# A change to a kernel

A Trainium2 kernel in raw Bass. Each change is traced through the code before it is run; then its result is given, and at the end why.

## The inputs

From the reference program:

~~~python
kernel_name = 'mk_conv_attn_hybrid_d2_conv_nchw128_r2_78ef41'
_drawn_inputs = setup_inputs
def setup_inputs(seed: int=0):
    np.random.seed(seed)
    _w = jnp.asarray
    def _rec_inputs():
        import jax
        import jax.numpy as jnp
        _gk = jax.random.key(seed)
        x = -0.0005207 + 1.001 * jax.random.normal(jax.random.fold_in(_gk, 1), (4, 64, 32, 32), jnp.float32)
        return x
    x = _rec_inputs()
    def _L0_conv_setup():
        import jax, jax.numpy as jnp
        import numpy as np
        B, C, H, W = (4, 64, 32, 32)
        MEDIA_C = 32
        key = jax.random.key(seed)
        ks = jax.random.split(key, 5)
        return {'x': jax.random.normal(ks[0], (B, C, H, W), dtype=jnp.float32), 'wq': jax.random.normal(ks[1], (MEDIA_C, C), dtype=jnp.float32) * (1.0 / np.sqrt(C)), 'wk': jax.random.normal(ks[2], (MEDIA_C, C), dtype=jnp.float32) * (1.0 / np.sqrt(C)), 'wv': jax.random.normal(ks[3], (MEDIA_C, C), dtype=jnp.float32) * (1.0 / np.sqrt(C)), 'wo': jax.random.normal(ks[4], (C, MEDIA_C), dtype=jnp.float32) * (1.0 / np.sqrt(MEDIA_C))}
    _L0_conv_all = _L0_conv_setup()
    _L0_conv_in = {k: v for k, v in _L0_conv_all.items() if k in ('wq', 'wk', 'wv', 'wo')}
    del _L0_conv_all
    def _L1_attn_setup():
        import jax, jax.numpy as jnp
        import numpy as np
        key = jax.random.key(seed)
        inputs = jax.random.normal(key, (4, 2048, 64), dtype=jnp.float32)
        return {'inputs': inputs}
    _L1_attn_all = _L1_attn_setup()
    _L1_attn_in = {k: v for k, v in _L1_attn_all.items() if k in ()}
    del _L1_attn_all
    def _L1_ffn_setup():
        import jax, jax.numpy as jnp
        import numpy as np
        B, N, D, C, E, K = (8, 4096, 64, 64, 8, 2)
        key = jax.random.key(seed)
        k0, k1, k2 = jax.random.split(key, 3)
        x = jax.random.normal(k0, (B, N, D), dtype=jnp.float32)
        router_w = jax.random.normal(k1, (D, E), dtype=jnp.float32) * 0.05
        router_b = jnp.zeros((E,), dtype=jnp.float32)
        expert_w = jax.random.normal(k2, (E, D, C), dtype=jnp.float32) * (1.0 / np.sqrt(D))
        expert_b = jnp.zeros((E, C), dtype=jnp.float32)
        return {'x': x, 'router_w': router_w, 'router_b': router_b, 'expert_w': expert_w, 'expert_b': expert_b}
    _L1_ffn_all = _L1_ffn_setup()
    _L1_ffn_in = {k: v for k, v in _L1_ffn_all.items() if k in ('router_w', 'router_b', 'expert_w', 'expert_b')}
    del _L1_ffn_all
    return {'x': x, 'L0_conv_wq': _L0_conv_in['wq'], 'L0_conv_wk': _L0_conv_in['wk'], 'L0_conv_wv': _L0_conv_in['wv'], 'L0_conv_wo': _L0_conv_in['wo'], 'L1_ffn_router_w': _L1_ffn_in['router_w'], 'L1_ffn_router_b': _L1_ffn_in['router_b'], 'L1_ffn_expert_w': _L1_ffn_in['expert_w'], 'L1_ffn_expert_b': _L1_ffn_in['expert_b']}
def setup_inputs(seed=0):
    import zlib
    import numpy as np
    out = dict(_drawn_inputs(seed))
    spreads = {'L1_ffn_router_b': (0.0, 0.1), 'L1_ffn_expert_b': (0.0, 0.274)}
    factors = {}
    for name, (base, spread) in spreads.items():
        noise = np.random.default_rng([zlib.crc32(name.encode()), seed]).standard_normal(out[name].shape)
        drawn = base * np.exp(spread * noise) if base else spread * noise
        out[name] = jnp.asarray(drawn.astype(out[name].dtype))
    for name, factor in factors.items():
        out[name] = (out[name] * factor).astype(out[name].dtype)
    return out
~~~

## The kernel

This version passes the check below. Parts that the changes do not touch are left out, as marked.

~~~python
from contextlib import ExitStack
import concourse.bass as bass
from concourse import mybir
ALU = mybir.AluOpType
ACT = mybir.ActivationFunctionType
AX = mybir.AxisListType
F32 = mybir.dt.float32
F32R = mybir.dt.float32r
F16 = mybir.dt.float16
P = 128
B, C, N, M, E = 4, 64, 1024, 32, 8
CHUNK = 512
T = N // P
EPS = 1e-5
ONE = M
ROW = 3 * M
ROOT_C = float(C) ** 0.5
SHIFT = float(C) / 2
RING = 3
DEEP = 4
# ... lines 21 to 25 left out
HEAD = [("w3", 0), ("q", 0), ("k", 0), ("vx", 0)] + per_tile("mx", 0) + [("q", 1), ("k", 1), ("mr", 0)]
FIRST = [("st0", 0), ("st1", 0), ("mx0", 1), ("st2", 0), ("mx1", 1), ("st3", 0), ("mx2", 1), ("mx3", 1), ("st4", 0),
         ("mx4", 1), ("st5", 0), ("mx5", 1), ("st6", 0), ("mx6", 1), ("st7", 0), ("mx7", 1), ("vx", 1), ("mr", 1),
         ("po", 0)]
SECOND = [("st0", 1), ("st1", 1), ("st2", 1), ("q", 2), ("st3", 1), ("k", 2), ("st4", 1), ("vx", 2), ("st5", 1),
          ("uT", 0), ("st6", 1), ("st7", 1)]
THIRD = [("s0", 0), ("s1", 0), ("po", 1), ("mx0", 2), ("s2", 0), ("mx1", 2), ("s3", 0), ("mx2", 2), ("s4", 0),
         ("mx3", 2), ("s5", 0), ("q", 3), ("uT", 1), ("mx4", 2), ("s6", 0), ("k", 3), ("mx5", 2), ("s7", 0),
         ("mx6", 2), ("mx7", 2), ("vx", 3), ("mr", 2)]
FOURTH = [(f"st{j}", 2) for j in range(6)] + [("wT", 0), ("st6", 2), ("st7", 2), ("rt", 0)]
FIFTH = [("s0", 1), ("s1", 1), ("po", 2), ("mx0", 3), ("s2", 1), ("mx1", 3), ("s3", 1), ("mx2", 3), ("e0", 0),
         ("s4", 1), ("mx3", 3), ("s5", 1), ("uT", 2), ("e1", 0), ("mx4", 3), ("s6", 1), ("mx5", 3), ("e2", 0),
         ("s7", 1), ("mx6", 3), ("mx7", 3), ("e3", 0), ("mr", 3)]
SIXTH = [("st0", 3), ("st1", 3), ("st2", 3), ("st3", 3), ("yT", 0), ("st4", 3), ("st5", 3), ("wT", 1), ("st6", 3),
         ("st7", 3), ("rt", 1)]
SEVENTH = [("s0", 2), ("s1", 2), ("po", 3), ("s2", 2), ("s3", 2), ("e0", 1), ("s4", 2), ("e1", 1), ("s5", 2),
           ("uT", 3), ("e2", 1), ("s6", 2), ("e3", 1), ("s7", 2)]
EIGHTH = [("s0", 3), ("s1", 3), ("s2", 3), ("s3", 3), ("yT", 1), ("s4", 3), ("s5", 3), ("wT", 2), ("s6", 3),
          ("rt", 2), ("s7", 3)]
TAIL = [("e0", 2), ("e1", 2), ("wT", 3), ("e2", 2), ("rt", 3), ("e3", 2), ("e0", 3), ("e1", 3), ("yT", 2),
        ("e2", 3), ("e3", 3)]
ORDER = HEAD + FIRST + SECOND + THIRD + FOURTH + FIFTH + SIXTH + SEVENTH + EIGHTH + TAIL
PLACE = {use: (n % RING, n) for n, use in enumerate(ORDER)}
def chunk(h):
    return slice(h * CHUNK, (h + 1) * CHUNK)
def col(tile):
    return (tile % 2) * CHUNK + (tile // 2) * P
def build(nc, x, wq, wk, wv, wo, rw, rb, ew, eb, out):
    ctx = ExitStack()
    with ctx:
        def sb(name, shape, dt=F32):
            return ctx.enter_context(nc.sbuf_tensor(name, shape, dt))
        def sem(name):
            return ctx.enter_context(nc.semaphore(name))
        def two(name, shape, dt=F32):
            return [sb(f"{name}_{n}", shape, dt) for n in range(2)]
        ident = sb("ident", [P, P])
        ident_h = sb("ident_h", [P, P], F16)
        ident_r = sb("ident_r", [P, P], F32R)
        filler = sb("filler", [P, CHUNK], F16)
        minus_half = sb("minus_half", [P, T])
        shift = sb("shift", [P, 1])
        ramp = sb("ramp", [P, T, E])
        w3 = sb("w3", [ROW, 2, C])
# ... lines 70 to 77 stand in the diff
        e2 = sb("e2", [P, E * C], F32R)
        r_in = sb("r_in", [P, E])
        r12 = sb("r12", [P, 2, E], F32R)
        rb_all = sb("rb_all", [P, E])
        eb_in = sb("eb_in", [T * E, C])
        eb_blk = sb("eb_blk", [T * E, T, C])
        tile_mask = sb("tile_mask", [T * E, T])
        xin = sb("xin", [P, B, N])
        xst = sb("xst", [P, N], F32R)
        qst = two("qst", [P, N], F32R)
        kst = two("kst", [P, N], F32R)
        val = two("val", [P, T, C])
        xt = two("xt", [P, T, C])
        tok1 = two("tok1", [P, T, C])
        u = two("u", [P, T, C])
        zst = two("zst", [P, N], F16)
        zsw = two("zsw", [P, N], F16)
        rsum2 = two("rsum2", [P, T])
        tok2 = two("tok2", [P, T, C])
        wst = two("wst", [P, N], F32R)
# ... lines 98 to 104 stand in the diff
        rinv1 = sb("rinv1", [P, T])
        tdiv = sb("tdiv", [P, T, C])
        stats1 = sb("stats1", [P, T, 6])
        sm1 = sb("sm1", [P, 7, T])
        cen1 = sb("cen1", [P, T, C])
        uhl = sb("uhl", [P, T, 3, C], F16)
        rinv2 = sb("rinv2", [P, T])
        att2 = sb("att2", [P, CHUNK])
# ... lines 113 to 134 left out
        ring = ctx.enter_context(nc.psum_tensor("ring", [P, RING, 2, CHUNK], F32))
        acc1 = ctx.enter_context(nc.psum_tensor("acc1", [P, CHUNK], F32))
        acc2 = ctx.enter_context(nc.psum_tensor("acc2", [P, CHUNK], F32))
        sum2 = [acc2, acc2, acc2, acc1]
        gates_at = [acc1, acc1, acc2, acc2]
        s_fill = sem("ring_filled")
        s_const = sem("const_ready")
        s_filler = sem("filler_ready")
        s_pool = sem("pool_step")
# ... lines 144 to 148 left out
        s_wr1 = sem("weights_rounded")
        s_wts = sem("weights_split")
        s_woT = sem("wo_turned")
        s_wblk = sem("wo_blk_ready")
        s_er = sem("experts_rounded")
        s_es = sem("experts_split")
        s_xr = sem("x_rounded")
        s_xs = sem("x_split")
        s_qr = sem("q_rounded")
        s_kr = sem("k_rounded")
# ... lines 159 to 164 stand in the diff
        s_mrow = sem("maxrow_ready")
        s_p1 = sem("probs1_ready")
        s_av1 = sem("agg_summed")
        s_agg = sem("agg_ready")
        s_po = sem("projection_read")
        s_t1 = sem("tok1_step")
        s_tk1 = sem("tok1_ready")
        s_ln1 = sem("ln1_step")
# ... lines 173 to 180 left out
        s_z = sem("z_ready")
# ... lines 182 to 206 left out
        s_prod = sem("prods_ready")
        s_half = sem("prods_used")
        s_tree = sem("tree_step")
        s_tail = sem("last_experts_summed")
        s_tail_v = sem("last_experts_summed_v")
        s_yT = sem("last_y_turned")
        s_y = sem("y_ready")
# ... lines 214 to 221 stand in the diff
            family, at = {"mx": s_mx, "st": s_p1, "s": s_p2, "e": s_prod}[name[:-1]], int(name[-1])
            return family, (T // 2 if name[0] == "e" else T) * b + at + 1
        def filled(engine, name, b):
            buf, n = PLACE[(name, b)]
            engine.wait_ge(s_fill, n + 1)
            return ring[:, buf]
        def flat(buf):
            return buf.rearrange("p a n -> p (a n)")
# ... lines 230 to 240 left out
        def _(sp):
# ... lines 242 to 245 left out
            for n, w in enumerate((wq, wk, wv)):
                sp.dma_start(w3[n * M:(n + 1) * M, :, :], w.unsqueeze(1).to_broadcast([M, 2, C])).then_inc(s_w3, 16)
            sp.wait_ge(s_const, 1)
# ... lines 249 to 254 left out
            sp.dma_start(rb_all[:, :], rb.rearrange("(a e) -> a e", a=1).to_broadcast([P, E])).then_inc(s_ew, 16)
# ... lines 256 to 265 left out
            for half_sum in range(2):
                sp.wait_ge(s_ob, B + half_sum)
                lo, hi = half_sum * CHUNK // 2, (half_sum + 1) * CHUNK // 2
                for h in range(2):
                    sp.dma_start(flat_out[b * C:(b + 1) * C, h * CHUNK + lo:h * CHUNK + hi],
                                 ob[b % 2][h * C:(h + 1) * C, lo:hi]).then_inc(s_out[b % 2], 16)
            sp.wait_ge(s_out[0], 2 * 32)
            sp.wait_ge(s_out[1], 3 * 32)
        @block.gpsimd
        def _(pool):
            pool.memset(wo4[:, :, :], 0.0).then_inc(s_const, 1)
            pool.memset(ident[:, :], 0.0).then_inc(s_pool, 1)
# ... lines 278 to 291 stand in the diff
            for home in range(2):
                pool.memset(gate[home][:, T:2 * T, :], 0.0)
            for e in range(E):
                pool.memset(ramp[:, :, e:e + 1], float(E - e))
            pool.memset(tile_mask[:, :], 1.0).then_inc(s_pool, 1)
            pool.wait_ge(s_pool, 5)
            pool.affine_select(out=tile_mask[:, :], in_=tile_mask[:, :], compare_op=ALU.is_ge, fill=0.0, base=0,
                               pattern=[[-E, T]], channel_multiplier=1).then_inc(s_pool, 1)
            pool.wait_ge(s_pool, 6)
            pool.affine_select(out=tile_mask[:, :], in_=tile_mask[:, :], compare_op=ALU.is_ge, fill=0.0, base=E - 1,
                               pattern=[[E, T]], channel_multiplier=-1).then_inc(s_const, 1)
# ... lines 303 to 306 left out
            def split_x(b):
                pool.wait_ge(s_xr, b + 2)
                first = xst[C:P, :]
                pool.tensor_tensor(first, xin[C:P, b, :], first.bitcast(F32), ALU.subtract).then_inc(s_xs, 1)
                pool.wait_ge(s_xs, b + 2)
            def sum_pair(b, g):
                pool.wait_ge(s_prod, (T // 2) * b + g + 1)
                p = prod[:, g]
                pool.tensor_tensor(half[:, :, :, :], p[:, 0:E // 2], p[:, E // 2:E], ALU.add).then_inc(s_half, 1)
                pool.wait_ge(s_half, (T // 2) * b + g + 1)
                pool.tensor_tensor(quart[:, :, :, :], half[:, 0:E // 4], half[:, E // 4:E // 2], ALU.add).then_inc(s_tree, 1)
                pool.wait_ge(s_tree, ((T // 2) * b + g) * 2 + 1)
                pool.tensor_tensor(ysum[:, 2 * g:2 * g + 2, :], quart[:, 0], quart[:, 1], ALU.add).then_inc(s_tree, 1)
                pool.wait_ge(s_tree, ((T // 2) * b + g) * 2 + 2)
            def residual(b):
                pool.tensor_tensor(yres[:, :, :], ysum[:, :, :], tok2[b % 2][:, :, :], ALU.add).then_inc(s_pool, 1)
                pool.wait_ge(s_pool, 7 + b)
# ... lines 324 to 326 left out
                pool.tensor_tensor(y[:, :, :], yres[:, :, :], ybias[:, :, :], ALU.add).then_inc(s_y, 1)
# ... lines 328 to 331 left out
            pool.wait_ge(s_const, 5)
# ... lines 333 to 347 left out
            for n, g in enumerate(ON_POOL):
                pool.wait_ge(s_prod, (T // 2) * (B - 1) + g + 1)
                pool.tensor_tensor(half[:, :, :, :], prod[:, g, 0:E // 2], prod[:, g, E // 2:E], ALU.add).then_inc(s_half, 1)
                pool.wait_ge(s_half, before_half + n + 1)
                pool.tensor_tensor(quart[:, :, :, :], half[:, 0:E // 4], half[:, E // 4:E // 2], ALU.add).then_inc(s_tree, 1)
                pool.wait_ge(s_tree, before_tree + n + 1)
                pool.tensor_tensor(ysum[:, 2 * g:2 * g + 2, :], quart[:, 0], quart[:, 1], ALU.add).then_inc(s_tail, 1)
                pool.wait_ge(s_tail, n + 1)
        @block.tensor
        def _(pe):
            taken = iter(range(len(ORDER)))
            def take(name, b):
                buf, n = PLACE[(name, b)]
# ... lines 361 to 366 stand in the diff
                buf = take(name, b)
                if b:
                    pe.wait_ge(s_xs, b + 2)
                for h in range(2):
                    if b == 0 and which == 0:
                        pe.wait_ge(s_xs, h + 1)
                    rows = xst[:, h * CHUNK:(h + 1) * CHUNK]
                    pe.matmul(buf[0:ROW, h, :], w1[:, which].rearrange("p r m -> p (r m)"), rows, start=True, stop=False)
                    mm = pe.matmul(buf[0:ROW, h, :], w2[:, which].rearrange("p r m -> p (r m)"), rows, start=False, stop=True)
                    if b == 0 and h == 0:
                        mm.then_inc(s_qk0, 1)
                mm.then_inc(s_fill, 1)
            def project_v(b):
# ... lines 380 to 388 stand in the diff
                if tile == 0:
                    pe.wait_ge(s_qs, b + 2)
                    pe.wait_ge(s_ks, b + 2)
                home = b % 2
                for h in range(2):
                    mm = pe.matmul(buf[:, h, :], kst[home][0:ROW, col(tile):col(tile) + P],
                                   qst[home][0:ROW, h * CHUNK:(h + 1) * CHUNK], start=True, stop=True)
                mm.then_inc(s_fill, 1)
# ... lines 397 to 414 stand in the diff
                for h in range(2):
                    mm = pe.matmul(acc[h * C:(h + 1) * C, :], stationary[:, j, :], prob[:, j % DEEP, h * CHUNK:(h + 1) * CHUNK],
                                   start=(j == 0), stop=(j == T - 1))
# ... lines 418 to 423 stand in the diff
                    pe.wait_ge(s_gbs, 1)
                weigh(acc1, val[b % 2], prob1, j, s_p1, s_av1, b)
            def weigh2(b, j):
                if j == 0 and b == 0:
                    pe.wait_ge(s_wblk, 2)
                if j == 0 and b in (1, 2):
                    pe.wait_ge(s_oT, b)
# ... lines 431 to 439 left out
            def project_out(b):
                buf = take("po", b)
# ... lines 442 to 444 left out
                for t in range(4):
                    o = (t % 2) * 2 * (C + 1)
                    mm = pe.matmul(buf[:, t // 2, o:o + 2 * (C + 1)], agg[:, t * P:(t + 1) * P],
                                   wo_blk[:, :, :].rearrange("p h c -> p (h c)"), start=True, stop=True)
                mm.then_inc(s_fill, 1)
            def u_transposed(b):
                buf = take("uT", b)
                pe.wait_ge(s_uh, b + 1)
                pe.wait_ge(s_u, b + 1)
                for which in (1, 0):
                    for tile in range(T):
                        c = col(tile)
                        mm = pe.transpose(buf[:, which, :].bitcast(F16)[:, c:c + P],
                                          uhl[:, tile, which:which + 2, :].rearrange("p a c -> p (a c)"), ident_h[:, :])
                    if which:
                        mm.then_inc(s_uT, 1)
                mm.then_inc(s_fill, 1)
            def scores2(b, j):
                buf = take(f"s{j}", b)
                if j == 0:
                    pe.wait_ge(s_z, 2 * (b + 1))
                straight, swapped = zst[b % 2], zsw[b % 2]
                z = straight[:, col(j):col(j) + P]
                for h in range(2):
                    pe.matmul(buf[:, h, :], z, straight[:, h * CHUNK:(h + 1) * CHUNK], start=True, stop=False)
                    mm = pe.matmul(buf[:, h, :], z, swapped[:, h * CHUNK:(h + 1) * CHUNK], start=False, stop=True)
                mm.then_inc(s_fill, 1)
            def y_transposed(b):
# ... lines 473 to 475 left out
                for t in range(4):
                    mm = pe.transpose(buf[:, 0, t * P:(t + 1) * P], y_flat[:, t * P:(t + 1) * P], ident[:, :])
                mm.then_inc(s_fill, 1)
            def att2_transposed(b):
                pe.wait_ge(s_att2, b + 1)
                for t in range(4):
                    mm = pe.transpose(sum2[b][:, t * P:(t + 1) * P], att2[:, t * P:(t + 1) * P], ident[:, :])
                mm.then_inc(s_o, 1)
            def w_transposed(b):
                buf = take("wT", b)
                for h in range(2):
                    pe.wait_ge(s_w, 2 * b + h + 1)
                    for tile in range(h, T, 2):
                        c = col(tile)
                        mm = pe.transpose(flat(buf)[:, c:c + P], wdup[:, tile].rearrange("p a c -> p (a c)"), ident[:, :])
                    mm.then_inc(s_fill if h else s_wT, 1)
            def route(b):
# ... lines 493 to 496 left out
                for tile in range(T):
                    toks = wst[b % 2][:, col(tile):col(tile) + P]
                    mm = pe.matmul(buf[:, 0, tile * 2 * E:(tile + 1) * 2 * E], toks, r12[:, :, :].rearrange("p a e -> p (a e)"),
                                   start=True, stop=True)
                mm.then_inc(s_fill, 1)
            def experts(b, g):
                buf = take(f"e{g}", b)
                for h in range(2):
                    toks = wst[b % 2][:, col(2 * g + h):col(2 * g + h) + P]
                    pe.matmul(buf[:, h, :], toks, e1[:, :], start=True, stop=False)
                    mm = pe.matmul(buf[:, h, :], toks, e2[:, :], start=False, stop=True)
                mm.then_inc(s_fill, 1)
            def gates_transposed(b):
# ... lines 510 to 514 left out
                pe.transpose(gates_at[b][:, 0:P], gate[b % 2][:, :, :].rearrange("p t e -> p (t e)"), ident[:, :]).then_inc(s_gT, 1)
# ... lines 516 to 519 left out
            def keep_clock(n, bank=acc1):
                for _ in range(n):
# ... lines 522 to 524 left out
            buf = take("w3", 0)
            pe.wait_ge(s_const, 2)
            pe.wait_ge(s_w3, 3 * 16)
            pe.transpose(buf[:, 0, 0:ROW], w3[:, :, :].rearrange("p a c -> p (a c)"), ident[0:ROW, 0:ROW]).then_inc(s_fill, 1)
            keep_clock(2)
            pe.wait_ge(s_wts, 3)
# ... lines 531 to 533 left out
            for tile in range(T):
                max_scores(0, tile)
                if tile >= RING - 1:
                    keep_clock(2)
            pe.wait_ge(s_wol, 2 * 16)
            pe.transpose(acc2[:, 0:C], wo4[:, :, :].rearrange("p a m -> p (a m)"), ident[0:C, 0:C]).then_inc(s_woT, 1)
# ... lines 540 to 542 left out
            max_row(0)
# ... lines 544 to 565 left out
            max_row(1)
# ... lines 567 to 608 left out
            for b in (2, 3):
# ... lines 610 to 639 left out
                max_row(b)
# ... lines 641 to 713 left out
            for t in SUM_ORDER:
                part_sum = (acc1, acc2)[t // 2][:, t % 2 * P:(t % 2 + 1) * P]
                pe.matmul(part_sum, tok2[(B - 1) % 2][:, 2 * t:2 * t + 2, :].rearrange("p h c -> p (h c)"), ident[:, :],
# ... lines 717 to 719 left out
                if t in ON_POOL or t == ON_VECTOR:
# ... lines 721 to 724 left out
                    mm = pe.matmul(part_sum, ysum[:, 2 * t:2 * t + 2, :].rearrange("p h c -> p (h c)"), ident[:, :],
                                   start=False, stop=True)
                else:
                    pe.wait_ge(s_prod, (T // 2) * (B - 1) + t + 1)
                    for e in range(E):
                        mm = pe.matmul(part_sum, prod[:, t, e].rearrange("p h c -> p (h c)"), ident[:, :],
                                       start=False, stop=(e == E - 1))
                mm.then_inc(s_yT, 1)
            assert next(taken, None) is None
        @block.scalar
        def _(act):
            def round_x(b):
                act.wait_ge(s_x[b], 32)
                act.activation(xst[:, :], xin[:, b, :], ACT.Copy).then_inc(s_xr, 1)
            def round_q(b):
                act.activation(qst[b % 2][0:ROW, :], flat(filled(act, "q", b))[0:ROW, :], ACT.Copy).then_inc(s_qr, 1)
            def round_k(b):
# ... lines 742 to 757 stand in the diff
                act.activation(prob2[:, j % DEEP, :], flat(filled(act, f"s{j}", b)), ACT.Exp, bias=shift[:, :],
                               accum_out=rsum2[b % 2][:, j:j + 1]).then_inc(s_p2, 1)
            def copy_agg(b):
                act.wait_ge(s_av1, b + 1)
                act.activation(agg[:, :], acc1[:, :], ACT.Copy).then_inc(s_agg, 1)
            def copy_att2(b):
                act.wait_ge(s_av2, b + 1)
                act.activation(att2[:, :], sum2[b][:, :], ACT.Copy).then_inc(s_att2, 1)
            def copy_high(b):
                act.wait_ge(s_un, b + 1)
                act.activation(uhl[:, :, 2, :], u[b % 2][:, :, :], ACT.Copy).then_inc(s_uh, 1)
            def stack_swapped(b):
                buf, _ = PLACE[("uT", b)]
                act.wait_ge(s_uT, b + 1)
                act.activation(zsw[b % 2][:, :], ring[:, buf, 1, :].bitcast(F16), ACT.Copy).then_inc(s_z, 1)
            def round_w(b):
                buf, used = PLACE[("wT", b)]
                for h in range(2):
                    if h:
                        act.wait_ge(s_fill, used + 1)
                    else:
                        act.wait_ge(s_wT, b + 1)
                    act.activation(wst[b % 2][:, h * CHUNK:(h + 1) * CHUNK], ring[:, buf, h, :], ACT.Copy).then_inc(s_wr, 1)
# ... lines 781 to 783 left out
            def copy_gates(b):
                act.wait_ge(s_gT, b + 1)
                act.activation(gate_t[:, :], gates_at[b][0:T * E, 0:P], ACT.Copy).then_inc(s_gt, 1)
            def copy_bias(b):
# ... lines 788 to 790 left out
                act.activation(ybias[:, :, :].rearrange("p t c -> p (t c)"), gates_at[b][:, :], ACT.Copy).then_inc(s_gbs, 1)
            def result(b):
                buf = filled(act, "yT", b)
                if b >= 2:
                    act.wait_ge(s_out[b % 2], 32)
                act.activation(ob[b % 2][:, :], buf[:, 0, :], ACT.Copy).then_inc(s_ob, 1)
            act.wait_ge(s_x[0], 32)
            for h in range(2):
                act.activation(xst[:, chunk(h)], xin[:, 0, chunk(h)], ACT.Copy).then_inc(s_xr, 1)
# ... lines 800 to 806 stand in the diff
                    if h == 0:
                        act.wait_ge(s_qk0, 1 if name == "q" else 2)
                    else:
                        act.wait_ge(s_fill, used + 1)
                    act.activation(dst[0:ROW, chunk(h)], ring[0:ROW, k, h, :], ACT.Copy).then_inc(s_rounded, 1)
            act.wait_ge(s_const, 3)
            values(0)
# ... lines 814 to 820 stand in the diff
            act.activation(e1[:, :], e_in[:, :, :].rearrange("p e c -> p (e c)"), ACT.Copy).then_inc(s_er, 1)
            act.activation(r12[:, 0, :], r_in[:, :], ACT.Copy).then_inc(s_er, 1)
            for j in range(4, T):
# ... lines 824 to 830 stand in the diff
            round_q(2)
            exp1(1, 3)
            round_k(2)
            exp1(1, 4)
            copy_high(0)
            values(2)
            round_x(3)
# ... lines 838 to 852 left out
            values(3)
            for b in (2, 3):
                if b == 3:
# ... lines 856 to 859 left out
                    copy_gates(0)
                    exp2(1, 3)
                    copy_bias(0)
                    exp2(1, 4)
                    copy_high(2)
                    exp2(1, 5)
                    stack_swapped(2)
# ... lines 867 to 873 stand in the diff
                        result(0)
                    if j == 5:
                        round_w(b - 2)
                gap_exp(b - 2)
            exp2(2, 0)
            copy_agg(3)
            exp2(2, 1)
# ... lines 881 to 908 left out
            for half_sum in range(2):
                act.wait_ge(s_yT, 2 * (half_sum + 1))
                cols = slice(half_sum * CHUNK // 2, (half_sum + 1) * CHUNK // 2)
                act.activation(ob[b % 2][:, cols], (acc1, acc2)[half_sum][:, 0:CHUNK // 2], ACT.Copy).then_inc(s_ob, 1)
        @block.vector
        def _(dve):
            def wide(a, n):
                return a.unsqueeze(2).to_broadcast([P, T, n])
            def split_q(b):
                dve.wait_ge(s_qr, b + 2)
                lo = qst[b % 2][M:2 * M, :]
                dve.tensor_tensor(lo, flat(filled(dve, "q", b))[M:2 * M, :], lo.bitcast(F32), ALU.subtract).then_inc(s_qs, 1)
            def split_k(b):
# ... lines 922 to 940 stand in the diff
                r4 = rinv1[:, :].rearrange("p (a t) -> p a t", a=2).unsqueeze(3)
                dve.reciprocal(r4, po[:, :, :, C:C + 1]).then_inc(s_t1, 1)
                dve.wait_ge(s_t1, b + 1)
# ... lines 944 to 950 stand in the diff
                ln = Steps(dve, s_ln, 3, b)
                for tile in range(T):
                    last = dve.bn_stats(stats[:, tile, :], tok[:, tile, :])
                ln.then(last)
                mean_e, var_e, mean_o, var_o = (stats[:, :, k] for k in (1, 2, 4, 5))
                dve.tensor_tensor(sm[:, 0, :], mean_e, mean_o, ALU.subtract)
                dve.scalar_tensor_tensor(out=sm[:, 4, :], in0=var_e, scalar=C * EPS, in1=var_o, op0=ALU.add, op1=ALU.add)
                ln.then(dve.tensor_tensor(sm[:, 1, :], mean_e, mean_o, ALU.add))
                dve.scalar_tensor_tensor(out=sm[:, 5, :], in0=sm[:, 0, :], scalar=C / 4.0, in1=sm[:, 0, :],
                                         op0=ALU.mult, op1=ALU.mult)
                ln.then(dve.tensor_scalar(sm[:, 6, :], sm[:, 1, :], -ROOT_C / 2, None, ALU.mult))
                ln.end()
                dve.tensor_tensor(sm[:, 2, :], sm[:, 4, :], sm[:, 5, :], ALU.add).then_inc(s_ve, 1)
                dve.scalar_tensor_tensor(out=cen[:, :, :], in0=tok[:, :, :], scalar=ROOT_C, in1=wide(sm[:, 6, :], C),
                                         op0=ALU.mult, op1=ALU.add).then_inc(s_cen, 1)
# ... lines 966 to 969 left out
            def normalize1(b):
# ... lines 971 to 973 left out
                dve.tensor_tensor(own[:, :, :], cen1[:, :, :], wide(sm1[:, 3, :], C), ALU.mult).then_inc(s_un, 1)
# ... lines 975 to 977 left out
                dve.tensor_tensor(uhl[:, :, 1, :], own[:, :, :], uhl[:, :, 0, :], ALU.subtract).then_inc(s_u, 1)
            def stack_u(b):
                buf = filled(dve, "uT", b)
                dve.tensor_copy(zst[b % 2][:, :], buf[:, 0, :].bitcast(F16)).then_inc(s_z, 1)
            def tokens2(b):
# ... lines 983 to 986 left out
                dve.tensor_tensor(odiv[:, :, :], sum2[b][:, :].rearrange("p (t c) -> p t c", c=C), wide(rinv2[:, :], C),
                                  ALU.mult).then_inc(s_oT, 1)
# ... lines 989 to 991 left out
                dve.tensor_tensor(tok2[b % 2][:, :, :], odiv[:, :, :], tok1[b % 2][:, :, :], ALU.add).then_inc(s_tk2, 1)
            def normalize2(b):
                dve.wait_ge(s_cen2, b + 1)
                dve.wait_ge(s_rs2, b + 1)
                for h in range(2):
                    tiles = slice(h, T, 2)
                    shape = [P, T // 2, 2, C]
                    dve.tensor_tensor(wdup[:, tiles, :, :], cen2[:, tiles, :].unsqueeze(2).to_broadcast(shape),
                                      sm2[:, 3, tiles].unsqueeze(2).unsqueeze(3).to_broadcast(shape), ALU.mult).then_inc(s_w, 1)
            def split_w(b):
                buf, _ = PLACE[("wT", b)]
                for h in range(2):
                    dve.wait_ge(s_wr, 2 * b + h + 1)
                    lo = wst[b % 2][C:P, h * CHUNK:(h + 1) * CHUNK]
                    dve.tensor_tensor(lo, ring[C:P, buf, h, :], lo.bitcast(F32), ALU.subtract).then_inc(s_ws, 1)
            def top2(b):
                buf = filled(dve, "rt", b)
                own = gate[b % 2]
                parts = buf[:, 0, 0:2 * T * E].rearrange("p (t a e) -> p t a e", a=2, e=E)
                dve.tensor_tensor(lg_1[:, :, :], parts[:, :, 0, :],
                                  rb_all[:, :].unsqueeze(1).to_broadcast([P, T, E]), ALU.add).then_inc(s_lg1, 1)
                dve.wait_ge(s_lg1, b + 1)
                dve.tensor_tensor(lg[:, :, :], parts[:, :, 1, :], lg_1[:, :, :], ALU.add).then_inc(s_lg, 1)
# ... lines 1015 to 1020 left out
                dve.tensor_tensor(gm[:, 2, :], top8[:, :, 1], top8[:, :, 0], ALU.subtract).then_inc(s_gap, 1)
                both = lg[:, :, :].unsqueeze(1).to_broadcast([P, 2, T, E])
                top.then(dve.tensor_tensor(cand[:, :, :, :], both, top8[:, :, 0:2].rearrange("p t n -> p n t").unsqueeze(3)
                                           .to_broadcast([P, 2, T, E]), ALU.is_equal))
                top.then(dve.tensor_tensor(cand[:, :, :, :], cand[:, :, :, :],
                                           ramp[:, :, :].unsqueeze(1).to_broadcast([P, 2, T, E]), ALU.mult))
                top.then(dve.tensor_reduce(gm[:, 0, :], cand[:, 0, :, :], AX.X, ALU.max))
                top.then(dve.tensor_tensor(pick1[:, :, :], cand[:, 0, :, :], wide(gm[:, 0, :], E), ALU.is_equal))
                dve.scalar_tensor_tensor(out=cand2[:, :, :], in0=pick1[:, :, :], scalar=-2.0 * E, in1=cand[:, 1, :, :],
                                         op0=ALU.mult, op1=ALU.add)
                dve.wait_ge(s_eg, b + 1)
                top.then(dve.tensor_scalar(gm[:, 4, :], gm[:, 3, :], 1.0, None, ALU.add))
# ... lines 1033 to 1035 left out
                top.then(dve.tensor_tensor(gm[:, 6, :], gm[:, 3, :], gm[:, 5, :], ALU.mult))
                dve.tensor_tensor(pick2[:, :, :], pick2[:, :, :], wide(gm[:, 6, :], E), ALU.mult)
                top.then(dve.tensor_tensor(pick1[:, :, :], pick1[:, :, :], wide(gm[:, 5, :], E), ALU.mult))
                top.end()
                dve.tensor_tensor(own[:, 0:T, :], pick1[:, :, :], pick2[:, :, :], ALU.add).then_inc(s_gate, 1)
            def weigh_experts(b, g):
                buf = filled(dve, f"e{g}", b)
                if g == 0:
                    dve.wait_ge(s_gate, b + 1)
                if b:
                    dve.wait_ge(s_half, (T // 2) * (b - 1) + g + 1)
                gates = gate[b % 2][:, 2 * g:2 * g + 2, :].unsqueeze(3).to_broadcast([P, 2, E, C])
                dve.tensor_tensor(prod[:, g].rearrange("p e h c -> p h e c"), buf.rearrange("p h (e c) -> p h e c", c=C),
                                  gates, ALU.mult).then_inc(s_prod, 1)
# ... lines 1050 to 1056 stand in the diff
                lo = xst[C:P, chunk(h)]
                dve.tensor_tensor(lo, xin[C:P, 0, chunk(h)], lo.bitcast(F32), ALU.subtract).then_inc(s_xs, 1)
            split_x0(0)
            buf = filled(dve, "w3", 0)
# ... lines 1061 to 1068 stand in the diff
                k, _ = PLACE[(name, 0)]
                for h in range(2):
# ... lines 1071 to 1077 stand in the diff
            split_q(1)
            max_row(0)
            split_k(1)
            dve.wait_ge(s_woT, 1)
            for h in range(2):
                dve.memset(wo_blk[h * C + ONE:h * C + ONE + 1, h, C:C + 1], 1.0)
                dve.tensor_copy(wo_blk[h * C:(h + 1) * C, h, 0:C], acc2[h * C:(h + 1) * C, 0:C]).then_inc(s_wblk, 1)
# ... lines 1085 to 1090 stand in the diff
            stats_of_1(0)
# ... lines 1092 to 1097 stand in the diff
            dve.tensor_tensor(r12[:, 1, :], r_in[:, :], r12[:, 0, :].bitcast(F32), ALU.subtract).then_inc(s_es, 1)
            dve.wait_ge(s_const, 5)
            dve.tensor_tensor(eb_blk[:, :, :], eb_in[:, :].unsqueeze(1).to_broadcast([T * E, T, C]),
                              tile_mask[:, :].unsqueeze(2).to_broadcast([T * E, T, C]), ALU.mult).then_inc(s_es, 1)
            stack_u(0)
            tokens1(1)
            row_max(2, 0)
            stats_of_1(1)
            row_max(2, 1)
            row_max(2, 2)
            normalize1(1)
            row_max(2, 3)
            split_q(3)
            stack_u(1)
            row_max(2, 4)
            split_k(3)
            row_max(2, 5)
# ... lines 1115 to 1120 stand in the diff
            normalize2(0)
            split_w(0)
            top2(0)
            tokens1(2)
            stats_of_1(2)
            row_max(3, 0)
            row_max(3, 1)
            normalize1(2)
            row_max(3, 2)
            weigh_experts(0, 0)
            row_max(3, 3)
            stack_u(2)
            weigh_experts(0, 1)
            row_max(3, 4)
            row_max(3, 5)
            weigh_experts(0, 2)
            row_max(3, 6)
            row_max(3, 7)
            negate_max(3)
            weigh_experts(0, 3)
            max_row(3)
# ... lines 1142 to 1172 left out
            dve.tensor_reduce(ysum[:, 2 * t:2 * t + 2, :], prod[:, t].rearrange("p e h c -> p h c e"), AX.X,
                              ALU.add).then_inc(s_tail_v, 1)
_INS = ["x", "L0_conv_wq", "L0_conv_wk", "L0_conv_wv", "L0_conv_wo", "L1_ffn_router_w", "L1_ffn_router_b",
        "L1_ffn_expert_w", "L1_ffn_expert_b"]
def kernel(**inputs):
# ... lines 1178 to 1183 left out
    for name in _INS:
        a = _np.ascontiguousarray(inputs[name])
        arrays[f"in_{name}"] = a
        args.append(nc.dram_tensor(f"in_{name}", a.shape, _mybir.dt.from_np(a.dtype), kind="ExternalInput").ap())
    shape = inputs["x"].shape
    args.append(nc.dram_tensor("out_0", shape, _mybir.dt.float32, kind="ExternalOutput").ap())
    build(nc, *args)
    return _run(nc, [arrays], core_ids=[0]).results[0]["out_0"]
~~~

## The check

Each version is built for the chip and then run in the instruction-level simulator with its race detector on. The run must end, and the outputs must be finite and agree with the reference within bounds. A version can fail by a data race, a semaphore race, a deadlock, NaN or inf, wrong values, a read of memory that it has not written, or a refusal by the build. The simulator fills memory that was never written with NaN and refuses most reads of bytes that still belong to an earlier tile.

## Change 1, to the kernel above

~~~diff
--- before.py
+++ after.py
@@ -70,8 +70,7 @@
         wo4 = sb("wo4", [C, 4, M])
         w1 = sb("w1", [P, 2, 3, M], F32R)
         w2 = sb("w2", [P, 2, 3, M], F32R)
-        vx1 = sb("vx1", [P, M + C], F32R)
-        vx2 = sb("vx2", [P, M + C], F32R)
+        vx = sb("vx", [P, M + C + M], F32R)
         wo_blk = sb("wo_blk", [P, 2, C + 1])
         e_in = sb("e_in", [P, E, C])
         e1 = sb("e1", [P, E * C], F32R)
@@ -98,7 +97,9 @@
         gate = two("gate", [P, 2 * T, E])
         ob = two("ob", [P, CHUNK])
         rowmax = sb("rowmax", [P, T])
-        nmax = sb("nmax", [P, T, ROW + 2], F32R)
+        nmax = sb("nmax", [P, ROW + 2 * T], F32R)
+        own_tile = sb("own_tile", [P, T])
+        vpart = sb("vpart", [P, T, M])
         prob1 = sb("prob1", [P, DEEP, N])
         prob2 = sb("prob2", [P, DEEP, N])
         agg = sb("agg", [P, CHUNK])
@@ -159,6 +160,8 @@
         s_qk0 = sem("chunk_projected")
         s_qs = sem("q_split")
         s_ks = sem("k_split")
+        s_v1 = sem("v_first_part")
+        s_v = sem("v_ready")
         s_vx = sem("v_and_x_ready")
         s_mx = sem("rowmax_ready")
         s_nm = sem("negmax_split")
@@ -214,8 +217,8 @@
         s_ob = sem("out_ready")
         s_out = [sem(f"out_stored{home}") for home in range(2)]
         def release(name, b):
-            table = {"w3": (s_wts, 3), "q": (s_qs, b + 2), "k": (s_ks, b + 2), "vx": (s_vx, 2 * b + 2),
-                     "mr": (s_mrow, 2 * b + 2), "po": (s_po, b + 1), "uT": (s_z, 2 * b + 2),
+            table = {"w3": (s_wts, 3), "q": (s_qs, b + 2), "k": (s_ks, b + 2), "vx": (s_vx, b + 1),
+                     "mr": (s_mrow, b + 1), "po": (s_po, b + 1), "uT": (s_z, 2 * b + 2),
                      "wT": (s_ws, 2 * b + 2), "rt": (s_lg, b + 1), "yT": (s_ob, b + 1)}
             if name in table:
                 return table[name]
@@ -278,14 +281,14 @@
             pool.wait_ge(s_pool, 1)
             pool.affine_select(out=ident[:, :], in_=ident[:, :], compare_op=ALU.not_equal, fill=1.0, base=0,
                                pattern=[[-1, P]], channel_multiplier=1).then_inc(s_const, 1)
-            pool.memset(nmax[:, :, :].bitcast(F32), 0.0)
+            pool.memset(nmax[:, :].bitcast(F32), 0.0)
             for home in range(2):
                 pool.memset(val[home][:, :, M + 1:C], 0.0)
                 pool.memset(val[home][:, :, ONE:ONE + 1], 1.0).then_inc(s_pool, 1)
             pool.wait_ge(s_pool, 3)
-            pool.memset(qst[0][ROW:ROW + 2, :].bitcast(F32), 1.0).then_inc(s_pool, 1)
+            pool.memset(qst[0][ROW:ROW + 2 * T, :].bitcast(F32), 1.0).then_inc(s_pool, 1)
             pool.wait_ge(s_pool, 4)
-            pool.memset(qst[1][ROW:ROW + 2, :].bitcast(F32), 1.0).then_inc(s_const, 1)
+            pool.memset(qst[1][ROW:ROW + 2 * T, :].bitcast(F32), 1.0).then_inc(s_const, 1)
             pool.wait_ge(s_const, 3)
             pool.memset(wo_blk[:, :, :], 0.0).then_inc(s_const, 1)
             pool.memset(minus_half[:, :], -0.5)
@@ -361,6 +364,8 @@
                 assert n == next(taken), (name, b)
                 if n >= RING:
                     pe.wait_ge(*release(*ORDER[n - RING]))
+                    if ORDER[n - RING][0] == "vx":
+                        pe.wait_ge(s_v, ORDER[n - RING][1] + 1)
                 return ring[:, buf]
             def project_qk(name, b):
                 which = "qk".index(name)
@@ -380,9 +385,8 @@
                 buf = take("vx", b)
                 for tile in range(T):
                     toks = xst[:, col(tile):col(tile) + P]
-                    o = (tile % 4) * (M + C)
-                    pe.matmul(buf[:, tile // 4, o:o + M + C], toks, vx1[:, :], start=True, stop=False)
-                    mm = pe.matmul(buf[:, tile // 4, o:o + M + C], toks, vx2[:, :], start=False, stop=True)
+                    o = (tile % 4) * P
+                    mm = pe.matmul(buf[:, tile // 4, o:o + P], toks, vx[:, :], start=True, stop=True)
                 mm.then_inc(s_fill, 1)
             def max_scores(b, tile):
                 buf = take(f"mx{tile}", b)
@@ -397,18 +401,15 @@
             def max_row(b):
                 buf = take("mr", b)
                 pe.wait_ge(s_nm, 2 * (b + 1))
-                for tile in range(T):
-                    c = col(tile)
-                    mm = pe.matmul(flat(buf)[0:ROW + 2, c:c + P], nmax[:, tile, :], ident_r[:, :], start=True, stop=True)
-                mm.then_inc(s_fill, 1)
+                pe.matmul(buf[0:ROW + 2 * T, 0, 0:P], nmax[:, :], ident_r[:, :], start=True, stop=True).then_inc(s_fill, 1)
             def scores1(b, j):
                 buf = take(f"st{j}", b)
                 if j == 0:
-                    pe.wait_ge(s_mrow, 2 * (b + 1))
+                    pe.wait_ge(s_mrow, b + 1)
                 home = b % 2
                 for h in range(2):
-                    mm = pe.matmul(buf[:, h, :], qst[home][0:ROW + 2, col(j):col(j) + P],
-                                   kst[home][0:ROW + 2, h * CHUNK:(h + 1) * CHUNK], start=True, stop=True)
+                    mm = pe.matmul(buf[:, h, :], qst[home][0:ROW + 2 * T, col(j):col(j) + P],
+                                   kst[home][0:ROW + 2 * T, h * CHUNK:(h + 1) * CHUNK], start=True, stop=True)
                 mm.then_inc(s_fill, 1)
             def weigh(acc, stationary, prob, j, s_p, s_sum, b):
                 pe.wait_ge(s_p, T * b + j + 1)
@@ -418,6 +419,8 @@
                 if j == T - 1:
                     mm.then_inc(s_sum, 1)
             def weigh1(b, j):
+                if j == 0:
+                    pe.wait_ge(s_v, b + 1)
                 if j == 0 and b:
                     pe.wait_ge(s_agg, b)
                 if j == 0 and b == 3:
@@ -742,16 +745,13 @@
                 act.activation(kst[b % 2][0:ROW, :], flat(filled(act, "k", b))[0:ROW, :], ACT.Copy).then_inc(s_kr, 1)
             def values(b):
                 buf = filled(act, "vx", b)
-                b4 = buf[:, :, 0:4 * (M + C)].rearrange("p a (t c) -> p a t c", c=M + C)
-                act.activation(val[b % 2][:, :, 0:M].rearrange("p (a t) c -> p a t c", a=2), b4[:, :, :, 0:M],
-                               ACT.Copy).then_inc(s_vx, 1)
+                b4 = buf[:, :, :].rearrange("p a (t c) -> p a t c", c=P)
+                act.activation(vpart[:, :, :].rearrange("p (a t) c -> p a t c", a=2), b4[:, :, :, 0:M],
+                               ACT.Copy).then_inc(s_v1, 1)
                 if b >= 2:
                     act.wait_ge(s_tk1, b - 1)
                 act.activation(xt[b % 2][:, :, :].rearrange("p (a t) c -> p a t c", a=2), b4[:, :, :, M:M + C],
                                ACT.Copy).then_inc(s_vx, 1)
-            def max_row(b):
-                buf = filled(act, "mr", b)
-                act.activation(kst[b % 2][ROW:ROW + 2, 0:CHUNK], buf[ROW:ROW + 2, 0, :], ACT.Copy).then_inc(s_mrow, 1)
             def exp1(b, j):
                 act.activation(prob1[:, j % DEEP, :], flat(filled(act, f"st{j}", b)), ACT.Exp).then_inc(s_p1, 1)
             def exp2(b, j):
@@ -800,7 +800,7 @@
             buf = filled(act, "w3", 0)
             for r in range(3):
                 act.activation(w1[:, :, r, :], buf[:, 0, 0:2 * M].rearrange("p (a m) -> p a m", a=2), ACT.Copy).then_inc(s_wr1, 1)
-            act.activation(vx1[:, 0:M], buf[:, 0, 2 * M:3 * M], ACT.Copy).then_inc(s_wr1, 1)
+            act.activation(vx[:, 0:M], buf[:, 0, 2 * M:3 * M], ACT.Copy).then_inc(s_wr1, 1)
             for name, dst, s_rounded in (("q", qst[0], s_qr), ("k", kst[0], s_kr)):
                 k, used = PLACE[(name, 0)]
                 for h in range(2):
@@ -814,7 +814,6 @@
             round_x(1)
             round_q(1)
             round_k(1)
-            max_row(0)
             for j in range(4):
                 exp1(0, j)
             act.wait_ge(s_ew, (5 + T) * 16)
@@ -824,7 +823,6 @@
                 exp1(0, j)
             copy_agg(0)
             values(1)
-            max_row(1)
             round_x(2)
             for j in range(3):
                 exp1(1, j)
@@ -867,7 +865,6 @@
                     exp2(1, 6)
                     exp2(1, 7)
                 copy_att2(b - 2)
-                max_row(b)
                 for j in range(T):
                     exp1(b, j)
                     if b == 3 and j == 3:
@@ -922,19 +919,30 @@
                 dve.wait_ge(s_kr, b + 2)
                 lo = kst[b % 2][2 * M:3 * M, :]
                 dve.tensor_tensor(lo, flat(filled(dve, "k", b))[2 * M:3 * M, :], lo.bitcast(F32), ALU.subtract).then_inc(s_ks, 1)
+            def values(b):
+                buf, _ = PLACE[("vx", b)]
+                dve.wait_ge(s_v1, b + 1)
+                b4 = ring[:, buf].rearrange("p a (t c) -> p a t c", c=P)
+                dve.tensor_tensor(val[b % 2][:, :, 0:M].rearrange("p (a t) c -> p a t c", a=2), b4[:, :, :, M + C:P],
+                                  vpart[:, :, :].rearrange("p (a t) c -> p a t c", a=2), ALU.add).then_inc(s_v, 1)
             def row_max(b, tile):
                 dve.tensor_reduce(rowmax[:, tile:tile + 1], flat(filled(dve, f"mx{tile}", b)), AX.X, ALU.max).then_inc(s_mx, 1)
             def negate_max(b):
                 dve.wait_ge(s_mx, T * (b + 1))
-                hi = nmax[:, :, ROW:ROW + 1]
-                rm = rowmax[:, :].unsqueeze(2)
+                hi = nmax[:, ROW:ROW + T]
+                rm = rowmax[:, :]
                 dve.tensor_scalar(hi, rm, -1.0, None, ALU.mult).then_inc(s_nm, 1)
                 dve.wait_ge(s_nm, 2 * b + 1)
-                dve.scalar_tensor_tensor(out=nmax[:, :, ROW + 1:ROW + 2], in0=rm, scalar=-1.0, in1=hi.bitcast(F32),
+                dve.scalar_tensor_tensor(out=nmax[:, ROW + T:ROW + 2 * T], in0=rm, scalar=-1.0, in1=hi.bitcast(F32),
                                          op0=ALU.mult, op1=ALU.subtract).then_inc(s_nm, 1)
             def max_row(b):
                 buf = filled(dve, "mr", b)
-                dve.tensor_copy(kst[b % 2][ROW:ROW + 2, CHUNK:N], buf[ROW:ROW + 2, 1, :]).then_inc(s_mrow, 1)
+                rows = slice(ROW, ROW + 2 * T)
+                shape = [2 * T, 2, T // 2, P]
+                mask = own_tile[rows, :].rearrange("r (g h) -> r h g", h=2)
+                dve.tensor_tensor(kst[b % 2][rows, :].rearrange("r (h g n) -> r h g n", h=2, n=P),
+                                  buf[rows, 0, 0:P].unsqueeze(1).unsqueeze(1).to_broadcast(shape),
+                                  mask.unsqueeze(3).to_broadcast(shape), ALU.mult).then_inc(s_mrow, 1)
             def tokens1(b):
                 buf = filled(dve, "po", b)
                 po = buf[:, :, 0:4 * (C + 1)].rearrange("p a (t c) -> p a t c", c=C + 1)
@@ -944,7 +952,7 @@
                 dve.tensor_tensor(tdiv[:, :, :].rearrange("p (a t) c -> p a t c", a=2), po[:, :, :, 0:C],
                                   r4.to_broadcast([P, 2, 4, C]), ALU.mult).then_inc(s_po, 1)
                 dve.wait_ge(s_po, b + 1)
-                dve.wait_ge(s_vx, 2 * b + 2)
+                dve.wait_ge(s_vx, b + 1)
                 dve.tensor_tensor(tok1[b % 2][:, :, :], tdiv[:, :, :], xt[b % 2][:, :, :], ALU.add).then_inc(s_tk1, 1)
             def norm_stats(tok, s_tok, stats, sm, cen, s_ln, s_ve, s_cen, b):
                 dve.wait_ge(s_tok, b + 1)
@@ -1050,7 +1058,9 @@
             dve.memset(filler[:, :], 1.0).then_inc(s_filler, 1)
             dve.wait_ge(s_const, 2)
             dve.tensor_copy(ident_r[:, :], ident[:, :])
-            dve.tensor_tensor(vx1[:, M:M + C], ident[:, 0:C], ident[:, C:P], ALU.add).then_inc(s_wts, 1)
+            dve.tensor_tensor(vx[:, M:M + C], ident[:, 0:C], ident[:, C:P], ALU.add).then_inc(s_wts, 1)
+            dve.tensor_tensor(own_tile[ROW:ROW + 2 * T, :], ident[ROW:ROW + 2 * T, ROW:ROW + T],
+                              ident[ROW:ROW + 2 * T, ROW + T:ROW + 2 * T], ALU.add)
             dve.memset(shift[:, :], -SHIFT).then_inc(s_shift, 1)
             def split_x0(h):
                 dve.wait_ge(s_xr, h + 1)
@@ -1061,8 +1071,7 @@
             dve.wait_ge(s_wr1, 4)
             dve.tensor_tensor(w2[:, :, :, :], buf[:, 0, 0:2 * M].rearrange("p (a m) -> p a m", a=2).unsqueeze(2)
                               .to_broadcast([P, 2, 3, M]), w1[:, :, :, :].bitcast(F32), ALU.subtract).then_inc(s_wts, 1)
-            dve.memset(vx2[:, M:M + C].bitcast(F32), 0.0)
-            dve.tensor_tensor(vx2[:, 0:M], buf[:, 0, 2 * M:3 * M], vx1[:, 0:M].bitcast(F32), ALU.subtract).then_inc(s_wts, 1)
+            dve.tensor_tensor(vx[:, M + C:P], buf[:, 0, 2 * M:3 * M], vx[:, 0:M].bitcast(F32), ALU.subtract).then_inc(s_wts, 1)
             split_x0(1)
             for name, dst, rows, s_rounded, s_split in (("q", qst[0], slice(M, 2 * M), s_qr, s_qs),
                                                         ("k", kst[0], slice(2 * M, 3 * M), s_kr, s_ks)):
@@ -1071,7 +1080,10 @@
                     dve.wait_ge(s_rounded, h + 1)
                     lo = dst[rows, chunk(h)]
                     dve.tensor_tensor(lo, ring[rows, k, h, :], lo.bitcast(F32), ALU.subtract).then_inc(s_split, 1)
-            for tile in range(T):
+            row_max(0, 0)
+            dve.wait_ge(s_const, 3)
+            values(0)
+            for tile in range(1, T):
                 row_max(0, tile)
             dve.wait_ge(s_const, 4)
             negate_max(0)
@@ -1085,6 +1097,7 @@
             for tile in range(T):
                 row_max(1, tile)
             negate_max(1)
+            values(1)
             dve.tensor_copy(ident_h[:, :], ident[:, :])
             max_row(1)
             tokens1(0)
@@ -1092,6 +1105,7 @@
             split_q(2)
             normalize1(0)
             split_k(2)
+            values(2)
             dve.wait_ge(s_er, 2)
             dve.tensor_tensor(e2[:, :], e_in[:, :, :].rearrange("p e c -> p (e c)"), e1[:, :].bitcast(F32),
                               ALU.subtract).then_inc(s_es, 1)
@@ -1115,6 +1129,7 @@
             row_max(2, 6)
             row_max(2, 7)
             negate_max(2)
+            values(3)
             max_row(2)
             tokens2(0)
             stats_of_2(0)
~~~

### Trace

1. Inventory, in diff order.
- `vx1`/`vx2` (96 columns each) become `vx` `[P, 128]`.
- `nmax` shrinks to `[P, 112]`; `own_tile` and single-buffered `vpart` are new.
- Semaphores `s_v1` and `s_v` are new; `release` counts for `vx` and `mr` become `b + 1`.
- Pool memsets of `qst` rows grow to 96:112.
- `take` also waits on `s_v` behind a `vx`.
- `project_v` issues one 128-column matmul per tile; `max_row` on PE issues one matmul; `scores1` contracts 112 rows; `weigh1` waits on `s_v`.
- ACT `values` writes `vpart`, then `xt`; ACT `max_row` goes.
- DVE gains `values` and a masked `max_row`; `negate_max` is reindexed; `tokens1` waits `s_vx >= b + 1`.
- DVE builds `own_tile` and the low part of `vx`; `values(0..3)` are placed.

2. Is `vx` fully written before `project_v(0)`? ACT writes columns 0:32 (fourth `s_wr1`), DVE writes 32:96 (first `s_wts`) and 96:128 (third `s_wts`). PE has `pe.wait_ge(s_wts, 3)`. DVE passes `s_wr1` 4 before the low part. All 128 columns are covered and the release of `w3` at 3 still counts right.

3. Is the value sum right? Tile 0 goes to bank 0 columns 0:128, tile 3 to 384:512, tile 4 to bank 1 column 0, tile 7 ends at 512. Each matmul is `start=True, stop=True`; the clearing of bits in a bank harms nothing, because no later matmul accumulates there. `v` is columns 0:32 plus 96:128, which equals the old two-matmul sum; `x` is 32:96, where the low matmul formerly added zero. Correct.

4. Is the row maximum placed correctly? `nmax` columns 96+t hold high parts and 104+t low parts. The matmul with `ident_r` puts tile t's 128 values on PSUM rows 96+t and 104+t. `own_tile` row 96+i is `ident[96+i, 96+t] + ident[96+i, 104+t]`, so it is 1 at t = i and, for rows 104+i, at t = i. The mask view `(g h) -> r h g` makes tile = 2g + h; the destination column is 512h + 128g = `col(tile)`. Tile 0 lands at 0, tile 3 at 640, tile 7 at 896. The other tiles get zero times finite values. Sixteen rows of ones in `qst` then add high and low for the owning tile only. The values agree with the old form.

5. Are the new operands written and legal? `own_tile` is written after `s_const` 2, and the next waited DVE increments reach PE by `s_wts` and come back through `s_fill`, long before `max_row(0)`. Its inputs both start at partition 96. DVE `max_row` has one PSUM input and one SBUF input, with three free dimensions, a rank `wdup` already uses. The `qst` rows reach PE through `s_const` 4 on DVE and then `s_mrow`. `kst` rows 96:112 are written over all 1024 columns. No unwritten byte is seen.

6. Can the reused buffers be overwritten early? `vpart` is rewritten by ACT `values(1)` after `vx` 1 is filled. `("vx", 0)` is n = 3, and n = 6 (`mx2`) waits `s_vx` 1 and `s_v` 1, so PE passed DVE `values(0)` before filling `vx` 1. The same holds later. `nmax` is rewritten by `negate_max(1)` after DVE `max_row(0)` saw the fill. Closed.

7. Does the new DVE placement deadlock? `values(0)` needs `s_v1` 1; ACT reaches it after the first q and k chunks and `s_const` 3, and DVE did the splits that `mx0` needs. `values(1)` needs ACT past `copy_agg(0)`; that needs `weigh1(0, 7)`, which needs `s_v` 1 already given; the omitted PE lines decide its exact position, but the old `vx` release carried the same order. `values(2)` follows `normalize1(0)`, which ACT `copy_high(0)` needs. ACT's `s_tk1` wait for b = 2 is 1, from the earlier `tokens1(0)`; for b = 3 it is 2, from `tokens1(1)`. No cycle shows.

8. Which instructions now read the `vx` ring slot? ACT: `act.activation(vpart...)` increments `s_v1`, then `act.activation(xt..., b4[:, :, :, M:M + C])` reads both banks again and increments `s_vx`. DVE: `dve.wait_ge(s_v1, b + 1)`, then a `tensor_tensor` whose `in0` is `b4[:, :, :, M + C:P]` in the same two banks, all 128 partitions. Does anything order the DVE read against the second ACT read?

9. For b = 0 the slot is 3 % 3 = 0. Before its read DVE has `row_max(0, 0)`, `s_const` 3 and `s_v1` 1; none comes from the second activation, whose increment is `s_vx`. ACT takes no wait on `s_v` before it. For b = 1 DVE waits `s_v1` 2 directly after `negate_max(1)`, and ACT goes straight on to `xt`. For b = 2 ACT's only extra wait is `s_tk1`, already satisfied. So the pair is open each time, and `s_v1` itself releases DVE just as ACT starts the other read.

10. Is read against read harmless because columns 32:96 and 96:128 differ? The Trainium skill's PSUM page says any two different engines on one bank and quadrant at once collide, ScalarE read with VectorE read included, at disjoint columns too, and colliding readers get wrong data. The rest of the kernel keeps to this: `split_w` waits `s_wr` per bank, `stack_u` and `stack_swapped` take banks 0 and 1, the old `max_row` pair took one bank each, and `w2` waits for `s_wr1` 4. The later `s_vx` and `s_v` waits in `take` order only PE's reuse, not the two readers.

11. Weighing: arithmetic, coverage and slot reuse hold. The one open place is the unordered ACT `xt` and DVE `values` access to the same PSUM banks, first met at b = 0 or 1. Forecast: a PSUM bank conflict reported as a data race; the doubt is whether the detector counts two reads.

Verdict before the run: it fails with a data race (chance of passing: 35 in 100).

### Result

The version failed with a data race.

~~~text
PsumBankConflict: PSUM bank conflict (core 0): DVE READ(ring) and the earlier Activation READ(ring) both use PSUM bank 0, partitions 0-31, and nothing orders them: the earlier instruction is Activation instruction #12 and engine DVE is only synchronized with Activation instructions through #11.
Prior Instruction I-1370 : ACT Activation out=[dt.float32@xt_0_set:[[512, 128], [1, 512]]] in=[dt.float32@ring_set+32:[[3072, 128], [128, 8], [1, 64]], 0, 1, 0] func=ActivationFunctionType.Copy  update:S[v_and_x_ready]++1
Current Instruction I-1643 : DVE TensorTensor wait:S[v_first_part]>=1 out=[dt.float32@val_0_set:[[512, 128], [64, 8], [1, 32]]] in=[dt.float32@ring_set+96:[[3072, 128], [128, 8], [1, 32]], dt.float32@vpart_set:[[256, 128], [1, 256]]] op=AluOpType.add  update:S[v_ready]++1
~~~

## Trying a fix

Steps 8 to 10 found this. I-1370 is the `xt` activation with increment `v_and_x_ready`, ACT #12. I-1643 waits only on `v_first_part`, which reaches #11, yet reads bank 0. DVE `values` must also wait on `s_vx`; that one place covers every b.

~~~diff
--- before.py
+++ after.py
@@ -923,4 +923,5 @@
                 buf, _ = PLACE[("vx", b)]
                 dve.wait_ge(s_v1, b + 1)
+                dve.wait_ge(s_vx, b + 1)
                 b4 = ring[:, buf].rearrange("p a (t c) -> p a t c", c=P)
                 dve.tensor_tensor(val[b % 2][:, :, 0:M].rearrange("p (a t) c -> p a t c", a=2), b4[:, :, :, M + C:P],
~~~

The increment of `s_vx` belongs to the second ACT read, so both reads of the slot end before DVE starts, and `s_v1` still covers `vpart`. The new wait adds only ACT's `s_tk1` counts 1 and 2 for b = 2 and 3; `tokens1(0)` and `tokens1(1)` stand earlier on DVE, so no cycle arises. The remaining doubt is a second fault in the untested masked row maximum or in left-out lines. Chance of passing: 85 in 100.

The patched version passed the check.

The run confirms that DVE's wait on `s_vx` behind ACT's second read leaves no unordered pair that the check reports; the patched version was not run on a chip. The patch cures the fault. It gives up only the overlap of the DVE sum with the `xt` copy, which was the conflict itself, and keeps the rest of the change. No other printed place needs mending.

## Why change 1 failed

The deciding rule is on the Trainium skill's PSUM page: ScalarE and VectorE must not be on one bank and quadrant at once, even when both only read and take disjoint columns. A chip would be harmed where the reads overlap: error status 1004 and mostly wrong data for the readers. How often they overlap there was not run. Before the change, both reads of a `vx` slot's values were ACT's own.

The trace in hindsight. The forecast was right, and steps 8 to 10 decided it. The result settles step 11's doubt "whether the detector counts two reads": it does, and it met the pair at b = 0. Step 7 rested on left-out PE lines for the exact position of `weigh1(0, 7)`; the patched version keeps the DVE placement and passes, so no deadlock lay there.

To carry over. When a change splits the reading of one PSUM slot between ScalarE and VectorE, check that every pair of their reads in one bank and quadrant is ordered, in either direction, even if both only read and take disjoint columns. A wait on an increment between the first engine's reads leaves its later read open.
